# A change to a kernel

A Trainium2 kernel in raw Bass. Each change is traced through the code before it is run; then its result is given, and at the end why.

## The inputs

The reference program's inputs, by name, type and shape:

~~~text
L0_attn_a_x: float32 [16, 256, 128]
L0_attn_a_w_in: float32 [384, 128]
L0_attn_a_b_in: float32 [384]
L0_attn_a_w_out: float32 [128, 128]
L0_attn_a_b_out: float32 [128]
L0_attn_b_W_x: float32 [128, 96]
L0_attn_b_W_dt: float32 [64, 128]
L0_attn_b_b_dt: float32 [128]
L0_attn_b_A_log: float32 [128, 16]
L0_attn_b_D: float32 [128]
L0_attn_b_W_out: float32 [128, 128]
L0_attn_b_b_out: float32 [128]
L0_ffn_gate_w: float32 [128, 8]
L0_ffn_w1: float32 [8, 128, 512]
L0_ffn_w2: float32 [8, 512, 128]
~~~

## The kernel

This version passes the check below. Parts that the changes do not touch are left out, as marked.

~~~python
from contextlib import ExitStack
import concourse.bass as bass
from concourse import mybir
P = 128
F32 = mybir.dt.float32
F32R = mybir.dt.float32r
U32 = mybir.dt.uint32
I32 = mybir.dt.int32
ALU = mybir.AluOpType
ACT = mybir.ActivationFunctionType
AX = mybir.AxisListType
LN_EPS = 1e-5
SCAN_EPS = 1e-12
class Progress:
    def __init__(self, sem, events):
        self.sem, self.events, self.told = sem, events, 0
    def at(self, event, b):
        return self.sem, b * len(self.events) + (self.events.index(event) + 1)
    def done(self, event):
        assert self.events[self.told % len(self.events)] == event, (event, self.events[self.told % len(self.events)])
        self.told += 1
        return self.sem, 1
def moe_hybrid_kernel(nc, x, wqkT, wvT, b_qk, b_v, woT, b_o, W_x, W_dt, b_dt, A_logT, D_skip, W_out, b_out2,
                      gate_w, w1, w2, out):
    NSEQ, L, D = x.shape
    T = L // P
# ... lines 27 to 30 left out
    R = W_dt.shape[0]
    N = A_logT.shape[0] // D
    SCALE = float(DH) ** -0.5
    assert D == P and T == 2 and FC == 4 and E == 8 and N == 16
    HALVES = 16
    NSC = 3
    ROUNDS = H
    GS = 4
    NG = NSEQ // GS
    K = 2
    GT = GS * T
    NSLOT = GT * K
    NB = (NSLOT * P - E) // P + E
    STORES = -(-NB // 4)
    WR = 4
    SCAN_LAG, TAIL_LAG, FIN_LAG = 6, 7, 13
    STEPS = NSEQ + FIN_LAG - 3
    CONSTS = 6 + 2 * E + 24 + 3 + 3
    HG = 4
    LOW_COPY = (2, 1)
    CHUNKS = T * N * D // 512
    x_v = x.rearrange("b (c p) d -> b p c d", p=P)
    out_v = out.rearrange("b (c p) d -> b p c d", p=P)
    ctx = ExitStack()
    with ctx:
        def sb(name, shape, dt=F32):
            return ctx.enter_context(nc.sbuf_tensor(name, shape, dt))
        def bank(name):
            return ctx.enter_context(nc.psum_tensor(name, [P, 512], F32))
        def sem(name):
            return ctx.enter_context(nc.semaphore(name))
# ... lines 62 to 66 left out
        after = sb("after", [P, P])
# ... lines 68 to 80 left out
        wx_s = sb("wx_s", [P, R + 2 * N])
        wdt_s = sb("wdt_s", [R, P])
# ... lines 83 to 94 left out
        a_xnT = sb("a_xnT", [P, L])
        qk = sb("qk", [P, HG, 2, L], F32R)
# ... lines 97 to 100 left out
        attsum = sb("attsum", [P, T, H])
        s_st = sb("s_st", [P, T, 6])
        s_mv = sb("s_mv", [P, T, 2])
        s_lv = sb("s_lv", [P, T])
        s_rs = sb("s_rs", [P, T])
        u_s = sb("u_s", [P, T, P])
        uT = sb("uT", [P, L])
        dlrT = sb("dlrT", [R, L])
# ... lines 109 to 115 stand in the diff
        Pw = sb("Pw", [P, T, N * D])
        ysum = sb("ysum", [P, 4 * D])
        y_s = sb("y_s", [P, T, P])
        uD = sb("uD", [P, T, P])
        p_st = sb("p_st", [P, T, 6])
        p_mv = sb("p_mv", [P, T, 2])
        p_lv = sb("p_lv", [P, T])
        p_rs = sb("p_rs", [P, T])
        p_xnT = sb("p_xnT", [P, L])
        xnb, top, topi, eb, gbuf, pos, tw = ({} for _ in range(7))
        for ly in (1, 2):
# ... lines 127 to 140 left out
        gt = sb("gt", [P, E, E])
        nb = sb("nb", [P, E])
        iend = sb("iend", [P, E])
        ist = sb("ist", [P, E])
        posf = sb("posf", [P, NSLOT])
        le = sb("le", [P, 24, E])
        cnt = sb("cnt", [P, 24])
        stage = sb("stage", [P, NB, P])
        wring = sb("wring", [P, WR, 2, FF])
        xT = sb("xT", [P, 2, P])
        hid = sb("hid", [P, 2, FF])
        eos = sb("eos", [P, 2, 4 * P])
        wcat = nc.dram_tensor("wcat", [E, P, 2 * FF], F32).ap()
        xg = nc.dram_tensor("xg", [NB * P, P], F32).ap()
        yg = {(ly, n): nc.dram_tensor(f"yg{ly}{n}", [NB * P, P], F32).ap() for ly in (1, 2) for n in range(2)}
        xg_v = xg.rearrange("(b p) d -> p b d", p=P)
        hb = [bank("h_bank0"), bank("h_bank1")]
        eo = bank("eo_bank")
# ... lines 159 to 164 stand in the diff
        c_pool, c_dve, c_act = sem("const_pool"), sem("const_dve"), sem("const_act")
        s_xin = [sem(f"xin_loaded{n}") for n in range(NSEQ)]
        s_zero = sem("xg_zeroed")
        s_scat = sem("rows_scattered")
        s_xg = [sem(f"stage_loaded{n}") for n in range(STORES)]
        s_yg = [sem(f"rows_stored{n}") for n in range(2)]
        s_g = {(ly, n): sem(f"gathered{ly}{n}") for ly in (1, 2) for n in range(2)}
        s_out = sem("out_stored")
        rounds = range(ROUNDS)
        GROUP_HALVES = range(1, 1 + HG)
        V_HALF = 5
        ROUND_HALVES = range(3, 15)
        def attn_rounds(half):
            if half not in ROUND_HALVES:
                return range(0)
            n, k = len(ROUND_HALVES), half - ROUND_HALVES[0]
            return range(k * ROUNDS // n, (k + 1) * ROUNDS // n)
        def in_halves(group, v, score, later=0):
            events = []
            for half in range(HALVES + 1):
                if half in GROUP_HALVES:
                    events.append(f"{group}{half - 1}")
                if half == V_HALF and v:
                    events.append(v)
                events += [f"{score}{r}" for r in attn_rounds(half - later)]
            return events
        attn_dve = Progress(sem("attn_dve"), ["st0", "stats0", "stats1", "xn0", "xn"] + in_halves("qk", "v", "max")
                            + ["rz", "attsum", "o", "x1"])
        attn_act = Progress(sem("attn_act"), ["ln", "rstd", "xnT"] + in_halves("qk", None, "exp", 1) + ["oT"])
        attn_pe = Progress(sem("attn_pe"), ["xnT"] + in_halves("qk", "v", "score") + ["oT", "out"])
# ... lines 195 to 201 stand in the diff
        scan_pe = Progress(sem("scan_pe"), ["uT", "xdbl", "dpre", "R"] + [f"S{k}" for k in chunks] + ["yT", "out"])
        ORDER = ([("arg", 0), ("arg", 1), ("arg", 2)],
                 [("arg", 3), ("arg", 4), ("arg", 5), ("arg", 6), ("arg", 7), ("add", 1), ("add", 2), ("add", 3)],
                 [("add", 5), ("add", 6), ("add", 7)])
        def order_events(order):
            return [e for w, k in order for e in [f"{w}{k}"] + ([f"half{k // 4}", f"y{k // 4}"] if w == "add" and k % 4 == 3 else [])]
        scan_pool = Progress(sem("scan_pool"), ["uD", "xb"] + order_events(ORDER[0] + ORDER[1] + ORDER[2]) + ["yD"])
        ROUTE = ["diff", "hot", "sum", "rec", "w", "inc", "gt", "nb", "iend", "ist", "a1", "a2", "a3", "a4", "posf", "pos", "le", "cnt", "eb"]
        prep_dve, prep_act, prep_pe, route_dve, route_act, route_pe, comb_dve = ({} for _ in range(7))
        for ly in (1, 2):
            prep_dve[ly] = Progress(sem(f"prep{ly}_dve"), ["st0", "stats0", "stats1", "xn0", "xn", "top0", "top1", "topi"])
            prep_act[ly] = Progress(sem(f"prep{ly}_act"), ["ln", "rstd", "xnT"])
            prep_pe[ly] = Progress(sem(f"prep{ly}_pe"), ["xnT", "lg"])
            route_dve[ly] = Progress(sem(f"route{ly}_dve"), ROUTE)
            route_act[ly] = Progress(sem(f"route{ly}_act"), ["texp"])
            route_pe[ly] = Progress(sem(f"route{ly}_pe"), ["cnt"])
            comb_dve[ly] = Progress(sem(f"comb{ly}_dve"), ["k0", "x"])
        blocks = range(NB)
        run_pe = Progress(sem("run_pe"), ["T0"] + [e for b in blocks for e in [f"up{b}"] + ([f"T{b + 1}"] if b + 1 < NB else [])
                                                   + ([f"dn{b - 1}"] if b else [])] + [f"dn{NB - 1}"])
        run_act = Progress(sem("run_act"), [f"h{b}" for b in blocks])
        run_dve = Progress(sem("run_dve"), ["xT0"] + [e for b in blocks for e in ([f"xT{b + 1}"] if b + 1 < NB else [])
                                                      + ([f"eo{(b - 2) // 4}"] if b % 4 == 1 and b > 4 else [])] + [f"eo{STORES - 1}"])
        RUNS = [(1, 0), (1, 1), (2, 0), (1, 2), (2, 1), (1, 3), (2, 2), (2, 3)]
        def run_first(ly, g):
            return (4 * g + 4, 2) if ly == 1 else (4 * g + 11, 1)
        def run_events(s, phase, half):
            events = []
            for r, (ly, g) in enumerate(RUNS):
                s0, p0 = run_first(ly, g)
                k = (2 * (s - s0) + phase - p0) * HALVES + half
                events += [(r, e) for e in range(NB + 2) if int(1 + 1.9 * e) == k]
            return events
        def mp_free_after(ly, b):
            return (route_dve[ly], "a2", b // GS) if b % GS == GS - 1 else (prep_dve[ly], "topi", b)
        def has(b):
            return not isinstance(b, int) or 0 <= b < NSEQ
        def wait_latest(eng, *uses):
            for progress, event, b in uses:
                if has(b):
                    eng.wait_ge(*progress.at(event, b))
                    return
# ... lines 244 to 249 left out
        def qk_bank(g):
            return (ma, mp)[g % 2]
# ... lines 252 to 259 left out
        def _(sp):
            def load_block_weights(r, b):
                ly = RUNS[r][0]
                n = r * NB + b
                if n >= WR:
                    sp.wait_ge(*run_pe.at(f"dn{(n - WR) % NB}", (n - WR) // NB))
                e = sp.value_load(eb[ly][0:1, b:b + 1], min_val=0, max_val=E - 1)
                sp.dma_start(wring[:, n % WR].rearrange("p a f -> p (a f)"),
                             wcat[bass.ds(e, 1)].rearrange("o p f -> p (o f)")).then_inc(w_ring[n % WR], 16)
            def load_stage(r, j):
                if j == 0:
                    sp.wait_ge(s_scat, 16 * NSLOT * (r + 1))
                    if r:
                        sp.wait_ge(*run_pe.at(f"T{NB - 1}", r - 1))
                n = slice(4 * j, min(4 * j + 4, NB))
                sp.dma_start(stage[:, n], xg_v[:, n]).then_inc(s_xg[j], 16)
            def store_rows(r, j):
                ly, g = RUNS[r]
                if j == 0 and g >= 2:
                    sp.wait_ge(*comb_dve[ly].at("x", GS * (g - 2) + GS - 1))
                sp.wait_ge(*run_dve.at(f"eo{j}", r))
                n = min(4, NB - 4 * j)
                sp.dma_start(yg[ly, g % 2].rearrange("(b p) d -> p b d", p=P)[:, 4 * j:4 * j + n],
                             eos[:, j % 2, 0:n * P].rearrange("p (b d) -> p b d", d=P)).then_inc(s_yg[j % 2], 16)
            sp.dma_start(X[:, 0], x_v[0]).then_inc(s_xin[0], 16)
            for dst, src in ((wqk_s, wqkT), (wv_s, wvT), (bqk_s, b_qk), (wo_s, woT)):
                sp.dma_start(dst[:], src).then_inc(w_attn, 16)
            for dst, src in ((bv_s, b_v), (bo_s, b_o)):
                sp.dma_start(dst[:], src.partition_broadcast(P)).then_inc(w_attn, 16)
            sp.dma_start(gate_s[:], gate_w).then_inc(w_gate, 16)
            for b in range(1, NSEQ):
                sp.dma_start(X[:, b], x_v[b]).then_inc(s_xin[b], 16)
            for e in range(E):
                sp.dma_start(wcat[e][:, 0:FF], w1[e]).then_inc(w_cat, 16)
                sp.dma_start(wcat[e][:, FF:2 * FF].rearrange("f (k d) -> f k d", k=FC),
                             w2[e].rearrange("(k f) d -> f k d", f=P)).then_inc(w_cat, 16)
            sp.wait_ge(c_pool, CONSTS)
            sp.dma_start(xg_v, stage[:]).then_inc(s_zero, 16)
            sp.wait_ge(w_cat, 16 * 2 * E)
            sp.wait_ge(s_zero, 16)
            for r, (ly, g) in enumerate(RUNS):
                sp.wait_ge(*route_dve[ly].at("eb", g))
                for b in range(WR):
                    load_block_weights(r, b)
                for j in range(STORES):
                    load_stage(r, j)
                for b in range(WR, NB):
                    load_block_weights(r, b)
                    if b % 4 == 3 and b >= 7:
                        store_rows(r, (b - 7) // 4)
                for j in range((NB - 8) // 4 + 1, STORES):
                    store_rows(r, j)
            sp.wait_ge(s_out, 16 * NSEQ)
        W_ATTN = 16 * 6
        W_SCAN = 16 * 7
        @block.gpsimd
        def _(pool):
            for dst, src in ((wx_s, W_x), (wdt_s, W_dt), (wout_s, W_out)):
                pool.dma_start(dst[:], src).then_inc(w_scan, 16)
            for dst, src in ((bdt_s, b_dt), (Abc, A_logT), (D_s, D_skip), (bout_s, b_out2)):
                pool.dma_start(dst[:], src.partition_broadcast(P)).then_inc(w_scan, 16)
# ... lines 321 to 343 left out
            def attn_residual(b):
                pool.wait_ge(s_xin[b], 16)
                pool.wait_ge(*attn_dve.at("xn", b))
                pool.tensor_tensor(X[:, b], X[:, b], bo_s[:].unsqueeze(1).broadcast_to([P, T, P]),
                                   ALU.add).then_inc(*attn_pool.done("xb"))
            def scan_exponents(b, k):
                c, s, _ = quarter(k)
                if k == 0:
                    pool.wait_ge(*scan_act.at("R", b))
                if k < SLOTS:
                    wait_latest(pool, (scan_dve, f"P{k + SLOTS}", b - 1))
                else:
                    pool.wait_ge(*scan_dve.at(f"P{k - SLOTS}", b))
                pool.tensor_tensor(exp_slot(k).rearrange("p (n d) -> p n d", d=D), Rs[:, c].unsqueeze(1).broadcast_to([P, 4, D]),
                                   Abc[:, s].rearrange("p (n d) -> p n d", d=D), ALU.mult).then_inc(*scan_pool.done(f"arg{k}"))
            def scan_sum(b, k):
                c = k // 4
                pool.wait_ge(*scan_dve.at(f"X{k}", b))
# ... lines 362 to 383 left out
            def scan_rest(b):
                pool.wait_ge(*scan_dve.at("u", b))
                wait_latest(pool, (scan_pool, "yD", b - 1))
                pool.tensor_tensor(uD[:], u_s[:], D_s[:].unsqueeze(1).broadcast_to([P, T, P]),
                                   ALU.mult).then_inc(*scan_pool.done("uD"))
                pool.tensor_tensor(X[:, b], X[:, b], bout_s[:].unsqueeze(1).broadcast_to([P, T, P]),
                                   ALU.add).then_inc(*scan_pool.done("xb"))
            def scan_skip(b):
                pool.wait_ge(*scan_pool.at("y1", b))
                pool.tensor_tensor(y_s[:], y_s[:], uD[:], ALU.add).then_inc(*scan_pool.done("yD"))
            def scatter_rows(ly, g):
                r = RUNS.index((ly, g))
                pool.wait_ge(*route_dve[ly].at("pos", g))
                if r:
                    for j in range(STORES):
                        pool.wait_ge(s_xg[j], 16 * r)
                else:
                    pool.wait_ge(s_zero, 16)
                for n in range(NSLOT):
                    pool.indirect_dma_start(xg, bass.IndirectOffsetOnAxis(ap=pos[ly][:, g % 2, n:n + 1], axis=0),
                                            xnb[ly][:, n // K], None).then_inc(s_scat, 16)
            def gather_rows(ly, b):
                g = b // GS
                r = RUNS.index((ly, g))
                for n in range(2):
                    pool.wait_ge(s_yg[n], 16 * (STORES // 2) * (r + 1))
                wait_latest(pool, (comb_dve[ly], "x", b - 2))
                for c in range(T):
                    for k in range(K):
                        n = ((b % GS) * T + c) * K + k
                        pool.indirect_dma_start(gbuf[ly][:, b % 2, c, k], None, yg[ly, g % 2],
                                                bass.IndirectOffsetOnAxis(ap=pos[ly][:, g % 2, n:n + 1], axis=0)).then_inc(s_g[ly, b % 2], 16)
            def phase1(s):
# ... lines 417 to 424 left out
                if has(s - SCAN_LAG):
                    gather_rows(1, s - SCAN_LAG)
# ... lines 427 to 431 left out
                if s == 0:
                    pool.wait_ge(c_act, 1)
                    pool.tensor_scalar(Abc[:], Abc[:], -1.0, None, ALU.mult).then_inc(c_pool, 1)
                    pool.wait_ge(c_pool, CONSTS + 1)
            def phase2(s):
                front = s - SCAN_LAG
# ... lines 438 to 445 left out
        def _(act):
# ... lines 447 to 453 left out
            def attn_xnT(b):
                act.wait_ge(*attn_pe.at("xnT", b))
                act.activation(a_xnT[:], ma[:, 0:L], ACT.Copy).then_inc(*attn_act.done("xnT"))
            def attn_qk(b, g):
# ... lines 458 to 460 left out
                for n in range(2):
                    last = act.activation(qk[:, g, n, :], qk_bank(g)[:, n * L:(n + 1) * L], ACT.Identity, bias=bqk_m[:, g, n:n + 1],
                                          scale=copy_rows[:, LOW_COPY[n]:LOW_COPY[n] + 1])
                last.then_inc(*attn_act.done(f"qk{g}"))
            def attn_exp(b, r):
                act.wait_ge(*attn_dve.at(f"max{r}", b))
                for c in range(T):
                    last = act.activation(sc[r % NSC][:, c * L:(c + 1) * L], sc[r % NSC][:, c * L:(c + 1) * L], ACT.Exp, bias=nmx[:, c, r:r + 1],
                                          accum_out=Z[:, c, r:r + 1])
                last.then_inc(*attn_act.done(f"exp{r}"))
            def attn_oT(b):
                act.wait_ge(*attn_pe.at("oT", b))
                act.activation(a_xnT[:], mp[:, 0:L], ACT.Copy).then_inc(*attn_act.done("oT"))
            def scan_uT(b):
                act.wait_ge(*scan_pe.at("uT", b))
                act.activation(uT[:], ma[:, 0:L], ACT.Copy).then_inc(*scan_act.done("uT"))
            def scan_xdbl(b):
                act.wait_ge(*scan_pe.at("xdbl", b))
                act.activation(dlrT[:], ma[0:R, 0:L], ACT.Copy).then_inc(*scan_act.done("dlr"))
                act.activation(bc[:], ma[:, L:L + T * 2 * N].rearrange("p (c n) -> p c n", c=T),
                               ACT.Copy).then_inc(*scan_act.done("bc"))
            def scan_softplus(b):
                act.wait_ge(*scan_dve.at("dneg", b))
                act.activation(dneg[:], dneg[:], ACT.Exp).then_inc(*scan_act.done("exp"))
                act.wait_ge(*scan_act.at("exp", b))
                act.activation(dneg[:], dneg[:], ACT.Ln, bias=ones[:, 0:1]).then_inc(*scan_act.done("log"))
            def scan_R(b):
                act.wait_ge(*scan_pe.at("R", b))
                act.activation(Rs[:], ma[:, 0:T * P].rearrange("p (c d) -> p c d", c=T),
                               ACT.Copy).then_inc(*scan_act.done("R"))
            def scan_E(b, k):
                act.wait_ge(*scan_pool.at(f"arg{k}", b))
                act.activation(exp_slot(k), exp_slot(k), ACT.Exp).then_inc(*scan_act.done(f"E{k}"))
            def scan_L(b, k):
                act.wait_ge(*scan_act.at(f"E{k}", b))
# ... lines 496 to 500 left out
                act.activation(rec_slot(k), exp_slot(k), ACT.Ln, bias=scan_eps[:]).then_inc(*scan_act.done(f"L{k}"))
            def scan_r(b, k):
                act.wait_ge(*scan_act.at(f"L{k}", b))
                act.activation(rec_slot(k), rec_slot(k), ACT.Exp, scale=-1.0).then_inc(*scan_act.done(f"r{k}"))
            def scan_exps(b, k):
                if k < CHUNKS:
                    scan_E(b, k)
                    scan_L(b, k)
                    scan_r(b, k)
            def scan_yT(b):
                act.wait_ge(*scan_pe.at("yT", b))
                act.activation(uT[:], mp[:, 0:L], ACT.Copy).then_inc(*scan_act.done("yT"))
            def prep_xnT(ly, b):
                act.wait_ge(*prep_pe[ly].at("xnT", b))
                act.activation(p_xnT[:], mp[:, 0:L], ACT.Copy).then_inc(*prep_act[ly].done("xnT"))
            def route_exp(ly, g):
                act.wait_ge(*route_dve[ly].at("diff", g))
                act.activation(texp[:], tdiff[:], ACT.Exp).then_inc(*route_act[ly].done("texp"))
            def hidden(r, b):
                act.wait_ge(*run_pe.at(f"up{b}", r))
                act.activation(hid[:, b % 2], hb[b % 2][:], ACT.Relu).then_inc(*run_act.done(f"h{b}"))
            def run_half(s, phase, half):
                for r, e in run_events(s, phase, half):
                    if 1 <= e <= NB:
                        hidden(r, e - 1)
# ... lines 526 to 533 stand in the diff
                        attn_xnT(a)
                    if half in GROUP_HALVES and has(a):
                        attn_qk(a, half - 1)
                    if half == 5 and has(tail):
                        scan_yT(tail)
                    if half == 7 and has(tail):
                        rstd(prep_act[2], prep_dve[2], tail, p_mv, p_lv, p_rs)
                    if half == 8 and has(tail):
# ... lines 542 to 547 left out
                    if half < HALVES:
                        run_half(s, 1, half)
            def phase2(s):
                a, front = s, s - SCAN_LAG
                for half in range(HALVES + 1):
# ... lines 553 to 555 left out
                    if half == 2 and has(front):
                        rstd(scan_act, scan_dve, front, s_mv, s_lv, s_rs)
# ... lines 558 to 562 left out
                        scan_xdbl(front)
                    if half == 5 and has(a):
                        rstd(prep_act[1], prep_dve[1], a, p_mv, p_lv, p_rs)
                    if half == 6 and has(a):
                        prep_xnT(1, a)
                    if half == 6 and has(front):
                        scan_softplus(front)
                    if half == 8 and has(front):
# ... lines 571 to 577 stand in the diff
                    if half < HALVES:
                        run_half(s, 2, half)
                if has(s - FIN_LAG):
                    for b in range(s - FIN_LAG, NSEQ if s == STEPS - 1 else s - FIN_LAG + 1):
                        act.wait_ge(*comb_dve[2].at("x", b))
                        act.dma_start(out_v[b], X[:, b]).then_inc(s_out, 16)
            run(phase1, phase2)
        @block.vector
        def _(dve):
# ... lines 587 to 590 left out
            dve.tensor_scalar(wqk_s[:, :, 0, :], wqk_s[:, :, 0, :], SCALE, None, ALU.mult).then_inc(c_dve, 1)
            dve.tensor_scalar(bqk_s[:, :, 0], bqk_s[:, :, 0], SCALE, None, ALU.mult).then_inc(c_dve, 1)
            dve.wait_ge(c_dve, 3)
            for n in range(2):
                r = LOW_COPY[n]
                dve.tensor_scalar(bqk_m[:, :, n], bqk_s[:, :, n], copy_rows[:, r:r + 1], None, ALU.mult).then_inc(c_dve, 1)
# ... lines 597 to 604 left out
            def normalise(progress, act_progress, b, mv, rs, dst, events):
                dve.wait_ge(*act_progress.at("rstd", b))
                for c in range(T):
                    dve.tensor_scalar(dst[:, c, :], X[:, b, c, :], mv[:, c, 0:1], rs[:, c:c + 1], ALU.subtract,
                                      ALU.mult).then_inc(*progress.done(events[c]))
            def attn_stats(b):
                dve.wait_ge(s_xin[b], 16)
                stats(attn_dve, b, a_st, a_mv)
            def attn_norm(b):
                normalise(attn_dve, attn_act, b, a_mv, a_rs, a_xn, ("xn0", "xn"))
            def attn_qk(b, g):
                dve.wait_ge(*attn_act.at(f"qk{g}", b))
                for n in range(2):
                    last = dve.scalar_tensor_tensor(out=qk[:, g, n, :], in0=qk_bank(g)[:, n * L:(n + 1) * L],
                                                    scalar=bqk_s[:, g, n:n + 1], in1=qk[:, g, n, :].bitcast(F32), op0=ALU.add,
                                                    op1=ALU.subtract)
                last.then_inc(*attn_dve.done(f"qk{g}"))
            def attn_v(b):
                dve.wait_ge(*attn_pe.at("v", b))
                dve.tensor_tensor(v_s[:], ma[:, 0:T * P].rearrange("p (c d) -> p c d", c=T),
                                  bv_s[:].unsqueeze(1).broadcast_to([P, T, P]), ALU.add).then_inc(*attn_dve.done("v"))
            def attn_max(b, r):
                dve.wait_ge(*attn_pe.at(f"score{r}", b))
                dve.tensor_reduce(nmx[:, :, r], sc[r % NSC][:].rearrange("p (c m) -> p c m", c=T), AX.X, ALU.max,
                                  negate=True).then_inc(*attn_dve.done(f"max{r}"))
            def attn_out(b):
                dve.wait_ge(*attn_act.at(f"exp{ROUNDS - 1}", b))
                dve.reciprocal(rz[:], Z[:]).then_inc(*attn_dve.done("rz"))
                dve.wait_ge(*attn_dve.at("rz", b))
                dve.tensor_tensor(attsum[:], Z[:], rz[:], ALU.mult).then_inc(*attn_dve.done("attsum"))
                dve.wait_ge(*attn_dve.at("attsum", b))
                dve.tensor_tensor(v_s[:].rearrange("p c (h d) -> p (c h) d", d=DH), v_s[:].rearrange("p c (h d) -> p (c h) d", d=DH),
                                  attsum[:].rearrange("p c h -> p (c h)").unsqueeze(2).broadcast_to([P, T * H, DH]),
                                  ALU.mult).then_inc(*attn_dve.done("o"))
            def attn_add(b):
                dve.wait_ge(*attn_pe.at("out", b))
                dve.wait_ge(*attn_pool.at("xb", b))
                dve.tensor_tensor(X[:, b], mp[:, 0:T * P].rearrange("p (c d) -> p c d", c=T), X[:, b],
                                  ALU.add).then_inc(*attn_dve.done("x1"))
            def scan_stats(b):
                dve.wait_ge(*comb_dve[1].at("x", b))
                stats(scan_dve, b, s_st, s_mv)
            def scan_norm(b):
                normalise(scan_dve, scan_act, b, s_mv, s_rs, u_s, ("u0", "u"))
            def scan_dpre(b):
                dve.wait_ge(*scan_pe.at("dpre", b))
                dve.tensor_tensor(delta[:], ma[:, 0:T * P].rearrange("p (c d) -> p c d", c=T),
                                  bdt_s[:].unsqueeze(1).broadcast_to([P, T, P]), ALU.add).then_inc(*scan_dve.done("dpre"))
                dve.wait_ge(*scan_dve.at("dpre", b))
                dve.scalar_tensor_tensor(out=dneg[:], in0=delta[:], scalar=-1.0, in1=delta[:], op0=ALU.mult,
                                         op1=ALU.min).then_inc(*scan_dve.done("dneg"))
            def scan_delta(b):
# ... lines 657 to 664 stand in the diff
                if k == 0:
                    dve.wait_ge(*scan_dve.at("du", b))
                    wait_latest(dve, (scan_pe, f"S{CHUNKS - 1}", b - 1))
                for n in states:
                    e = exp_slot(k)[:, (n % 4) * D:(n % 4 + 1) * D]
                    last = dve.scalar_tensor_tensor(out=Pw[:, c, n * D:(n + 1) * D], in0=e, scalar=bc[:, c, n:n + 1], in1=du[:, c, :], op0=ALU.mult, op1=ALU.mult)
                last.then_inc(*scan_dve.done(f"P{k}"))
            def scan_weigh(b, k):
                c, _, states = quarter(k)
                dve.wait_ge(*scan_pe.at(f"S{k}", b))
                dve.wait_ge(*scan_act.at(f"r{k}", b))
                for n in states:
                    s = slice((n % 4) * D, (n % 4 + 1) * D)
                    last = dve.scalar_tensor_tensor(out=rec_slot(k)[:, s], in0=sc[k % NSC][:, s], scalar=bc[:, c, N + n:N + n + 1],
                                                    in1=rec_slot(k)[:, s], op0=ALU.mult, op1=ALU.mult)
                last.then_inc(*scan_dve.done(f"X{k}"))
            def scan_add(b):
                dve.wait_ge(*scan_pe.at("out", b))
                dve.wait_ge(*scan_pool.at("xb", b))
                dve.tensor_tensor(X[:, b], mp[:, 0:T * P].rearrange("p (c d) -> p c d", c=T), X[:, b],
                                  ALU.add).then_inc(*scan_dve.done("x3"))
            def prep_stats(ly, b):
                dve.wait_ge(*(attn_dve.at("x1", b) if ly == 1 else scan_dve.at("x3", b)))
# ... lines 688 to 693 left out
            def prep_top(ly, b):
# ... lines 695 to 697 left out
                for c in range(T):
                    dve.max(top[ly][:, q * T + c, :], mp[:, L + c * E:L + (c + 1) * E]).then_inc(*pr.done(f"top{c}"))
                dve.wait_ge(*pr.at("top1", b))
                dve.memset(tick[:, 2:3], 0.0)
                for c in range(T):
                    last = dve.max_index(topi[ly][:, q * T + c, :], top[ly][:, q * T + c, :], mp[:, L + c * E:L + (c + 1) * E])
# ... lines 704 to 711 left out
            def route_weights(ly, g):
# ... lines 713 to 718 left out
                dve.tensor_tensor(tw[ly][:, g % 2], texp[:], trec[:].unsqueeze(2).broadcast_to([P, GT, K]), ALU.mult).then_inc(*ro.done("w"))
            def route_slots(ly, g):
# ... lines 721 to 724 left out
                dve.tensor_tensor_scan(inc[:].rearrange("p e j -> p (e j)"), seg[:].rearrange("p e j -> p (e j)"), mp[:, n:2 * n],
                                       0.0, ALU.mult, ALU.add).then_inc(*ro.done("inc"))
# ... lines 727 to 732 left out
                dve.tensor_tensor_scan(iend[:], ones[:, 0:E], nb[:], 0.0, ALU.mult, ALU.add).then_inc(*ro.done("iend"))
# ... lines 734 to 739 left out
                dve.scalar_tensor_tensor(out=rk[:], in0=ist[:].unsqueeze(2).broadcast_to([P, E, NSLOT]), scalar=float(P), in1=rk[:],
                                         op0=ALU.mult, op1=ALU.add).then_inc(*ro.done("a3"))
            def route_rows(ly, g):
                ro = route_dve[ly]
                dve.wait_ge(*ro.at("a3", g))
                dve.tensor_tensor(rk[:], rk[:], hot[:], ALU.mult).then_inc(*ro.done("a4"))
# ... lines 746 to 754 left out
                if g:
                    dve.wait_ge(*run_pe.at(f"dn{NB - 1}", RUNS.index((ly, g - 1))))
                dve.tensor_scalar(eb[ly][:], cnt[:], float(E - 1), None, ALU.min).then_inc(*ro.done("eb"))
            def combine(ly, b):
                cd, g = comb_dve[ly], b // GS
                dve.wait_ge(s_g[ly, b % 2], 16 * T * K * (b // 2 + 1))
                dve.wait_ge(*(attn_dve.at("x1", b) if ly == 1 else scan_dve.at("x3", b)))
                for k in range(K):
                    if k:
                        dve.wait_ge(*cd.at("k0", b))
                    for c in range(T):
                        last = dve.scalar_tensor_tensor(out=X[:, b, c], in0=gbuf[ly][:, b % 2, c, k], scalar=tw[ly][:, g % 2, (b % GS) * T + c, k:k + 1],
                                                        in1=X[:, b, c], op0=ALU.mult, op1=ALU.add)
                    last.then_inc(*cd.done("k0" if k == 0 else "x"))
            def block_xT(r, b):
                dve.wait_ge(*run_pe.at(f"T{b}", r))
                dve.tensor_copy(xT[:, b % 2], hb[b % 2][:, 0:P]).then_inc(*run_dve.done(f"xT{b}"))
            def block_out(r, j):
                b = min(4 * j + 3, NB - 1)
                dve.wait_ge(*run_pe.at(f"dn{b}", r))
                if j < 2:
                    if r:
                        dve.wait_ge(s_yg[j % 2], 16 * (STORES // 2) * r)
                else:
                    dve.wait_ge(s_yg[j % 2], 16 * ((STORES // 2) * r + j // 2))
                n = (b - 4 * j + 1) * P
                dve.tensor_copy(eos[:, j % 2, 0:n], eo[:, 0:n]).then_inc(*run_dve.done(f"eo{j}"))
            def run_half(s, phase, half):
                for r, e in run_events(s, phase, half):
                    if e < NB:
                        block_xT(r, e)
                    if e % 4 == 2 and e > 5:
                        block_out(r, (e - 3) // 4)
                    if e == NB + 1:
                        block_out(r, STORES - 1)
            def phase1(s):
                a, tail = s, s - TAIL_LAG
                for half in range(HALVES + 1):
                    if half == 0 and a == 0:
                        attn_stats(0)
# ... lines 795 to 802 stand in the diff
                        attn_v(a)
                    if half == 6 and has(tail):
                        scan_add(tail)
                        prep_stats(2, tail)
                    if half == 7 and has(tail):
                        prep_norm(2, tail)
                    if half == 9 and has(tail):
# ... lines 810 to 820 left out
                    if half < HALVES:
                        run_half(s, 1, half)
                    if half == HALVES and has(a):
                        attn_out(a)
            def phase2(s):
                a, front = s, s - SCAN_LAG
                for half in range(HALVES + 1):
# ... lines 828 to 840 left out
                        prep_top(1, a)
                    if half == 7 and has(a + 1):
                        attn_norm(a + 1)
                    if half == 8 and has(a) and a % GS == GS - 1:
                        route_hot(1, a // GS)
                    if half == 10 and has(a) and a % GS == GS - 1:
                        route_weights(1, a // GS)
# ... lines 848 to 856 stand in the diff
                    if half == 8 and has(s - FIN_LAG):
                        for b in range(s - FIN_LAG, NSEQ if s == STEPS - 1 else s - FIN_LAG + 1):
                            combine(2, b)
                    if half < HALVES:
                        run_half(s, 2, half)
                    if half == 5 and has(a + 1):
                        attn_stats(a + 1)
            run(phase1, phase2)
        @block.tensor
        def _(pe):
# ... lines 867 to 870 left out
            pe.wait_ge(w_gate, 16)
            def transposes(dst, src, progress, event):
                for c in range(T):
                    last = pe.transpose(dst[:, c * P:(c + 1) * P], src[:, c, :], ident[:])
                last.then_inc(*progress.done(event))
            def token_products(dst, srcT, w, progress, event):
                for c in range(T):
# ... lines 878 to 884 stand in the diff
                if g == 0:
                    pe.wait_ge(*attn_act.at("xnT", b))
                elif g == 1:
                    if b:
                        pe.wait_ge(*Progress.at(*mp_free_after(1, b - 1)))
                else:
                    pe.wait_ge(*attn_dve.at(f"qk{g - 2}", b))
                for n in range(2):
                    last = pe.matmul(qk_bank(g)[:, n * L:(n + 1) * L], wqk_s[:, g, n, :], a_xnT[:], start=True, stop=True)
                last.then_inc(*attn_pe.done(f"qk{g}"))
            def attn_v(b):
                pe.wait_ge(*attn_dve.at(f"qk{HG - 2}", b))
                token_products(ma, a_xnT, wv_s, attn_pe, "v")
            def attn_score(b, r):
                g, j = r // HG, r % HG
                if j == 0:
                    pe.wait_ge(*attn_dve.at(f"qk{g}", b))
                if r >= NSC:
                    pe.wait_ge(*attn_act.at(f"exp{r - NSC}", b))
                else:
                    wait_latest(pe, (scan_dve, f"X{last_chunk[r]}", b - TAIL_LAG), (attn_act, f"exp{last_round[r]}", b - 1))
                rows = slice(32 * j, 32 * j + 3 * DH)
                for c in range(T):
                    last = pe.matmul(sc[r % NSC][:, c * L:(c + 1) * L], qk[rows, g, 0, c * P:(c + 1) * P], qk[rows, g, 1, :],
                                     start=True, stop=True)
                last.then_inc(*attn_pe.done(f"score{r}"))
            def attn_oT(b):
                if has(b - TAIL_LAG):
                    pe.wait_ge(*Progress.at(*mp_free_after(2, b - TAIL_LAG)))
                pe.wait_ge(*attn_dve.at("o", b))
                transposes(mp, v_s, attn_pe, "oT")
            def attn_proj(b):
# ... lines 917 to 923 stand in the diff
                pe.wait_ge(*scan_act.at("uT", b))
                pe.matmul(ma[0:R, 0:L], wx_s[:, 0:R], uT[:], start=True, stop=True)
                for c in range(T):
                    o = L + c * 2 * N
                    last = pe.matmul(ma[:, o:o + 2 * N], uT[:, c * P:(c + 1) * P], wx_s[:, R:R + 2 * N], start=True, stop=True)
                last.then_inc(*scan_pe.done("xdbl"))
            def scan_dpre(b):
                pe.wait_ge(*scan_act.at("bc", b))
                token_products(ma, dlrT, wdt_s, scan_pe, "dpre")
            def scan_R(b):
                pe.wait_ge(*scan_dve.at("delta", b))
                pe.matmul(ma[:, 0:P], after[:], delta[:, 0, :], start=True, stop=False)
                pe.matmul(ma[:, 0:P], ones[:], delta[:, 1, :], start=False, stop=True)
                pe.matmul(ma[:, P:2 * P], after[:], delta[:, 1, :], start=True, stop=True).then_inc(*scan_pe.done("R"))
            def scan_sums(b, k):
                c, s, _ = quarter(k)
                pe.wait_ge(*scan_dve.at(f"P{k}", b))
                if k >= NSC:
                    pe.wait_ge(*scan_dve.at(f"X{k - NSC}", b))
                else:
                    wait_latest(pe, (attn_act, f"exp{last_round[k]}", b + SCAN_LAG), (scan_dve, f"X{last_chunk[k]}", b - 1))
# ... lines 945 to 950 left out
            def scan_yT(b):
                if has(b + TAIL_LAG):
                    pe.wait_ge(*attn_dve.at(f"qk{HG - 1}", b + TAIL_LAG))
# ... lines 954 to 959 left out
            def scan_proj(b):
                pe.wait_ge(*scan_act.at("yT", b))
# ... lines 962 to 966 left out
            def prep_logits(ly, b):
                pe.wait_ge(*prep_act[ly].at("xnT", b))
                for c in range(T):
                    last = pe.matmul(mp[:, L + c * E:L + (c + 1) * E], p_xnT[:, c * P:(c + 1) * P], gate_s[:], start=True, stop=True)
# ... lines 971 to 977 left out
            def block_T(r, b):
                if b % 4 == 0:
                    pe.wait_ge(s_xg[b // 4], 16 * (r + 1))
                if b >= 2:
                    pe.wait_ge(*run_act.at(f"h{b - 2}", r))
                elif r:
                    pe.wait_ge(*run_act.at(f"h{NB - 2 + (b + NB) % 2}", r - 1))
                pe.transpose(hb[b % 2][:, 0:P], stage[:, b], ident[:]).then_inc(*run_pe.done(f"T{b}"))
            def block_up(r, b):
                n = r * NB + b
                pe.wait_ge(*run_dve.at(f"xT{b}", r))
                pe.wait_ge(w_ring[n % WR], 16 * (n // WR + 1))
                for k in range(FC):
                    f = slice(k * P, (k + 1) * P)
                    last = pe.matmul(hb[b % 2][:, f], wring[:, n % WR, 0, f], xT[:, b % 2], start=True, stop=True)
                last.then_inc(*run_pe.done(f"up{b}"))
            def block_down(r, b):
                n = r * NB + b
                pe.wait_ge(*run_act.at(f"h{b}", r))
                if b % 4 == 0:
                    if b:
                        pe.wait_ge(*run_dve.at(f"eo{b // 4 - 1}", r))
                    elif r:
                        pe.wait_ge(*run_dve.at(f"eo{STORES - 1}", r - 1))
                o = (b % 4) * P
                for k in range(FC):
                    f = slice(k * P, (k + 1) * P)
                    last = pe.matmul(eo[:, o:o + P], hid[:, b % 2, f], wring[:, n % WR, 1, f], start=(k == 0), stop=(k == FC - 1))
                last.then_inc(*run_pe.done(f"dn{b}"))
            def run_half(s, phase, half):
                for r, e in run_events(s, phase, half):
                    if e == 0:
                        block_T(r, 0)
                    elif e <= NB:
                        block_up(r, e - 1)
                        if e < NB:
# ... lines 1014 to 1016 left out
                    else:
                        block_down(r, NB - 1)
            def phase1(s):
                a, tail = s, s - TAIL_LAG
                for half in range(HALVES):
# ... lines 1022 to 1043 left out
            def phase2(s):
                a, front = s, s - SCAN_LAG
                for half in range(HALVES):
# ... lines 1047 to 1070 left out
def kernel(**inputs):
# ... lines 1072 to 1076 left out
    D = a["L0_attn_a_x"].shape[-1]
# ... lines 1078 to 1109 left out
~~~

## The check

Each version is built for the chip and then run in the instruction-level simulator with its race detector on. The run must end, and the outputs must be finite and agree with the reference within bounds. A version can fail by a data race, a semaphore race, a deadlock, NaN or inf, wrong values, a read of memory that it has not written, or a refusal by the build. The simulator fills memory that was never written with NaN and refuses most reads of bytes that still belong to an earlier tile.

## Change 1, to the kernel above

~~~diff
--- before.py
+++ after.py
@@ -109,7 +109,6 @@
         bc = sb("bc", [P, T, 2 * N])
         dneg = sb("dneg", [P, T, P])
         delta = sb("delta", [P, T, P])
-        du = sb("du", [P, T, P])
         Rs = sb("Rs", [P, T, P])
         SLOTS, REC_SLOTS = 4, 6
         rings = sb("rings", [P, SLOTS + REC_SLOTS, 4 * D])
@@ -159,6 +158,7 @@
         sc = [bank(f"sc_bank{n}") for n in range(NSC)]
         ma = bank("mix_bank")
         mp = bank("prep_bank")
+        du = ma[:, L:].rearrange("p (c d) -> p c d", c=T)
         w_attn, w_scan, w_gate = (sem(f"w_{n}") for n in ("attn", "scan", "gate"))
         w_cat = sem("w_cat")
         w_ring = [sem(f"w_ring{n}") for n in range(WR)]
@@ -195,7 +195,7 @@
         attn_pool = Progress(sem("attn_pool"), ["xb"])
         chunks = range(CHUNKS)
         scan_dve = Progress(sem("scan_dve"), ["st0", "stats0", "stats1", "u0", "u", "dpre", "dneg", "delta", "du", "P0", "P1", "P2",
-                                              "X0", "P3", "X1", "P4", "X2", "P5", "X3", "P6", "X4", "P7", "X5", "X6", "X7",
+                                              "X0", "P3", "X1", "P4", "X2", "P5", "X3", "P6", "P7", "X4", "X5", "X6", "X7",
                                               "x3"])
         scan_act = Progress(sem("scan_act"), ["ln", "rstd", "uT", "dlr", "bc", "exp", "log", "R", "E0", "L0", "r0"]
                             + [e for k in range(1, CHUNKS) for e in (f"E{k}", f"L{k}", f"r{k}")] + ["yT"])
@@ -526,8 +526,6 @@
             def phase1(s):
                 a, tail, front = s, s - TAIL_LAG, s - SCAN_LAG
                 for half in range(HALVES + 1):
-                    if half <= 1 and has(tail):
-                        scan_exps(tail, 7 + half)
                     if half == 0 and has(a):
                         if a == 0:
                             rstd(attn_act, attn_dve, 0, a_mv, a_lv, a_rs)
@@ -571,7 +569,7 @@
                         scan_R(front)
                     if half == 9 and has(a) and a % GS == GS - 1:
                         route_exp(1, a // GS)
-                    if 9 <= half < HALVES and has(front):
+                    if 9 <= half and has(front):
                         scan_exps(front, half - 9)
                     if half == 7 and has(a + 1):
                         rstd(attn_act, attn_dve, a + 1, a_mv, a_lv, a_rs)
@@ -657,8 +655,10 @@
                 dve.wait_ge(*scan_act.at("log", b))
                 dve.scalar_tensor_tensor(out=delta[:], in0=delta[:], scalar=0.0, in1=dneg[:], op0=ALU.max,
                                          op1=ALU.add).then_inc(*scan_dve.done("delta"))
+            def scan_du(b):
                 dve.wait_ge(*scan_dve.at("delta", b))
-                dve.tensor_tensor(du[:], delta[:], u_s[:], ALU.mult).then_inc(*scan_dve.done("du"))
+                dve.wait_ge(*scan_act.at("R", b))
+                dve.tensor_tensor(du, delta[:], u_s[:], ALU.mult).then_inc(*scan_dve.done("du"))
             def scan_inputs(b, k):
                 c, _, states = quarter(k)
                 dve.wait_ge(*scan_act.at(f"L{k}", b))
@@ -795,8 +795,6 @@
                         attn_norm(0)
                     if half < 4 and has(tail):
                         scan_weigh(tail, 4 + half)
-                    if half == 0 and has(tail):
-                        scan_inputs(tail, 7)
                     if half in GROUP_HALVES and has(a):
                         attn_qk(a, half - 1)
                     if half == V_HALF and has(a):
@@ -848,9 +846,11 @@
                         route_slots(1, a // GS)
                     if half == 11 and has(a) and a % GS == GS - 1:
                         route_rows(1, a // GS)
+                    if half == 8 and has(front):
+                        scan_du(front)
                     if 12 <= half < HALVES and has(front):
                         scan_weigh(front, half - 12)
-                    if 9 <= half < HALVES and has(front):
+                    if 9 <= half and has(front):
                         scan_inputs(front, half - 9)
                     if half == 6 and has(front):
                         scan_delta(front)
@@ -878,7 +878,7 @@
                     last = pe.matmul(dst[:, c * P:(c + 1) * P], srcT[:, c * P:(c + 1) * P], w[:], start=True, stop=True)
                 last.then_inc(*progress.done(event))
             def attn_xnT(b):
-                wait_latest(pe, (scan_act, "R", b - SCAN_LAG - 1), (attn_dve, "v", b - 1))
+                wait_latest(pe, (scan_dve, f"P{CHUNKS - 1}", b - SCAN_LAG - 1), (attn_dve, "v", b - 1))
                 pe.wait_ge(*attn_dve.at("xn", b))
                 transposes(ma, a_xn, attn_pe, "xnT")
             def attn_qk(b, g):
@@ -917,7 +917,7 @@
                 pe.wait_ge(*attn_act.at("oT", b))
                 token_products(mp, a_xnT, wo_s, attn_pe, "out")
             def scan_uT(b):
-                wait_latest(pe, (attn_dve, "v", b + SCAN_LAG), (scan_act, "R", b - 1))
+                wait_latest(pe, (attn_dve, "v", b + SCAN_LAG), (scan_dve, f"P{CHUNKS - 1}", b - 1))
                 pe.wait_ge(*scan_dve.at("u", b))
                 transposes(ma, u_s, scan_pe, "uT")
             def scan_xdbl(b):
~~~

### Trace

1. Hunks in order.
 - `du = sb(...)` is removed.
 - `du = ma[:, L:].rearrange(...)` places it in mix_bank, columns 256..511.
 - `scan_dve` lists P7 before X4.
 - ACT's phase1 `scan_exps(tail, 7 + half)` is removed, and its phase2 range becomes `9 <= half`, so half 16 is included.
 - `scan_du` is split from `scan_delta` and also waits on `scan_act` "R".
 - DVE's phase1 `scan_inputs(tail, 7)` is removed, `scan_du` is added at half 8, and `scan_inputs` reaches half 16.
 - PE's `attn_xnT` and `scan_uT` wait on P7 in place of R.

2. Shapes and legality. T=2, P=128, L=256, so `ma[:, 256:512]` is 256 fp32 columns, viewed as [128, 2, 128]. That matches delta and u_s. The bank is [P, 512] F32, so the view ends at its edge. `ma` and T are both defined above the line. `dve.tensor_tensor(du, delta[:], u_s[:], ...)` has two SBUF inputs, both starting at partition 0, and a 4-byte PSUM output. In `scan_inputs`, in0 is an exp slot in SBUF, the scalar `bc[:, c, n:n + 1]` is SBUF and in1 `du[:, c, :]` is PSUM. The Trainium skill (PSUM) allows VectorE one PSUM tensor input, and there is exactly one. The Pool engine, which may not touch PSUM, has no printed use of du.

3. Event order on DVE. CHUNKS = 2*16*128/512 = 8. Phase2 of a step gives: half 6 delta, half 8 du, half 9 P0, 10 P1, 11 P2, 12 X0 P3, 13 X1 P4, 14 X2 P5, 15 X3 P6, 16 P7. The weigh range stops at `half < HALVES`. The next phase1, where tail is the old front, gives X4 at half 0 and X5, X6, X7 at halves 1 to 3, then x3 at half 6. The new list reads "X3", "P6", "P7", "X4", "X5", "X6", "X7", "x3", so `done` asserts the right names. Waits go by name through `at`, so the changed index carries over.

4. Event order on ACT. Half 9 gives k=0 and half 16 gives k=7: E7, L7, r7. The removed phase1 call issued k=7 at half 0 and k=8 at half 1, the latter stopped by `if k < CHUNKS`. All eight chunks are still issued once, before yT at half 5. Both ACT and DVE loop `range(HALVES + 1)` in phase2, so half 16 exists.

5. Does du overwrite live bytes of ma? Columns 256..319 hold the B/C product from `scan_xdbl`; ACT copies them out at "bc". PE's dpre waits on bc, DVE's delta follows dpre, PE's R waits on delta, ACT's R waits on PE's R. `scan_du` holds `dve.wait_ge(*scan_act.at("R", b))`, so both the bc read and the Rs read of columns 0..255 have completed. The PE writes of dpre and R are complete too. The du write therefore has mix_bank alone.

6. Who next touches mix_bank while P0..P7 read it? The skill counts any two-engine overlap in a bank and quadrant as a collision, even at different columns. The printed users are attention's xnT, qk0, qk2 and v, and the scan's uT, xdbl, dpre and R.
 - First trips: `attn_xnT(b)` for b=1..6 has b-7 negative and waits v(b-1); no du exists before step 6.
 - At b=7, it waits P7 of 0, the scan of step 6's phase2. At b=15, it waits P7 of 8.
 - The second candidate v(b-1) is implied: P7(b-7) follows R(b-7), hence uT(b-7), which waits v(b-1).
 - `scan_uT(b)` for b=0..9 waits v(b+6), whose xnT(b+6) already waited P7(b-1) when b≥1. For b=10..15 it waits P7(b-1) directly.
 - qk and v writes follow xnT through ACT's a_xnT copy.
 Every later writer is behind P7, whose semaphore comes from the last of its four instructions on the in-order DVE queue.

7. Same-engine reads. du reads delta after an explicit wait on "delta". P0 waits "du", and P1..P7 follow on the same queue. The next writers of delta (dpre of b+1) and u_s (normalise of b+1) are later DVE instructions and come after P7 has consumed du.

8. Can the new P7 wait on PE close a cycle? P7 needs L7, and ahead of it on the DVE queue X3 and P6. L7 needs E7, E7 needs arg7, and arg7 waits P3 from half 12. On Pool arg7 stands directly after arg6 in ORDER[1], and arg6 was already needed by P6. X3 needs S3, which must lie ahead of `attn_xnT(a+1)` on PE. PE's phase bodies are left out. ACT copies xnT at phase1 half 0 and X3 falls in phase2 half 15; the printed lines show nothing that puts xnT of the next step ahead of S3.

9. L7 overwrites a ring slot. With six rec slots, chunk 7 presumably reuses chunk 1's; the waiting lines 496 to 500 are left out. X0..X3 all stand before P7 on DVE, and ACT's L6→L7 order is unchanged; only the output DMA, and possibly unseen half-16 work, moved behind it. A wait on add1 to add3 can thus be met before half 16 ends.

10. Does S7, or the reuse of exp slots, rely on X4 before P7? `scan_sums` waits both P7 and X{7-3}=X4 by name. `scan_exponents` for k<4 waits P{k+4} of b-1, which does not concern X4. `scan_weigh` for X4 waits S4 and r4; S4 needs P4 and X1. Neither is after P7. No proxy is broken in the printed lines.

11. Could `scan_du` at half 8 stall DVE against ACT's `scan_R`, also at half 8? ACT's earlier items wait on DVE work of half 7 or less: stats(a+1) at half 5, dneg before delta at half 6. PE's R needs delta from half 6. The expert run is the remaining link: PE's dn{b} with b%4==0 waits eo, which DVE issues after `scan_du` if the halves coincide. NB = 2040//128 + 8 = 23. The events e=6, 10, 14, 18, 22 give k = 12, 20, 27, 35, 42. For layer 1, phase2 halves are 12, 11 (27 is phase1), 3 and 10 at most; for layer 2, phase2 halves are 4 and 11. None is 8. Correction: for layer 1, k=27 lies in phase1, so its phase2 halves are 12, 3 and 10; the conclusion stands. `route_hot` stands before `scan_du` in half 8, so PE's count is not held up.

12. Weighing. No certain fault was found. The riskiest access is DVE's P reads of mix_bank up to half 16 against the next attention transposes; `wait_latest(pe, (scan_dve, f"P{CHUNKS - 1}", b - SCAN_LAG - 1), ...)` closes it. The residual risk is a deadlock through the unseen PE order or the unseen L7 wait. The forecast is a pass.

Verdict before the run: it passes the check (chance of passing: 85 in 100).

### Result

The version passed the check. It also gave the right result on a Trainium2 chip.

## Why change 1 passed

A near version failed with a data race:

~~~text
PsumBankConflict: PSUM bank conflict (core 0): DVE WRITE(eo_bank) and the earlier PE WRITE(eo_bank) both use PSUM bank 2, partitions 0-31, and nothing orders them: the earlier instruction is PE instruction #768 and engine DVE is only synchronized with PE instructions through #759.
Prior Instruction I-13560 :  PE Matmult out=[dt.float32@eo_bank_set+128:[[512, 128], [1, 128]]] in=[dt.float32@wring_set+896:[[4096, 128], [1, 128]], dt.float32@hid_set+896:[[1024, 128], [1, 128]]] start_tensor_calc=False stop_tensor_calc=True tile_size=(128, 128) tile_position=(0, 0)  update:S[run_pe]++1
[cut]
~~~

From that version to this one (the hunks that bear on the fault; 15 others are left out):

~~~diff
--- before.py
+++ after.py
@@ -156,8 +156,8 @@
         hb = [bank("h_bank0"), bank("h_bank1")]
         eo = bank("eo_bank")
-        du = eo[:, 2 * P:].rearrange("p (c d) -> p c d", c=T)
         sc = [bank(f"sc_bank{n}") for n in range(NSC)]
         ma = bank("mix_bank")
         mp = bank("prep_bank")
+        du = ma[:, L:].rearrange("p (c d) -> p c d", c=T)
         w_attn, w_scan, w_gate = (sem(f"w_{n}") for n in ("attn", "scan", "gate"))
         w_cat = sem("w_cat")
@@ -659,5 +656,7 @@
                 dve.scalar_tensor_tensor(out=delta[:], in0=delta[:], scalar=0.0, in1=dneg[:], op0=ALU.max,
                                          op1=ALU.add).then_inc(*scan_dve.done("delta"))
+            def scan_du(b):
                 dve.wait_ge(*scan_dve.at("delta", b))
+                dve.wait_ge(*scan_act.at("R", b))
                 dve.tensor_tensor(du, delta[:], u_s[:], ALU.mult).then_inc(*scan_dve.done("du"))
             def scan_inputs(b, k):
@@ -850,7 +847,9 @@
                     if half == 11 and has(a) and a % GS == GS - 1:
                         route_rows(1, a // GS)
+                    if half == 8 and has(front):
+                        scan_du(front)
                     if 12 <= half < HALVES and has(front):
                         scan_weigh(front, half - 12)
-                    if 9 <= half < HALVES and has(front):
+                    if 9 <= half and has(front):
                         scan_inputs(front, half - 9)
                     if half == 6 and has(front):
@@ -880,5 +879,5 @@
                 last.then_inc(*progress.done(event))
             def attn_xnT(b):
-                wait_latest(pe, (scan_act, "R", b - SCAN_LAG - 1), (attn_dve, "v", b - 1))
+                wait_latest(pe, (scan_dve, f"P{CHUNKS - 1}", b - SCAN_LAG - 1), (attn_dve, "v", b - 1))
                 pe.wait_ge(*attn_dve.at("xn", b))
                 transposes(ma, a_xn, attn_pe, "xnT")
@@ -919,5 +918,5 @@
                 token_products(mp, a_xnT, wo_s, attn_pe, "out")
             def scan_uT(b):
-                wait_latest(pe, (attn_dve, "v", b + SCAN_LAG), (scan_act, "R", b - 1))
+                wait_latest(pe, (attn_dve, "v", b + SCAN_LAG), (scan_dve, f"P{CHUNKS - 1}", b - 1))
                 pe.wait_ge(*scan_dve.at("u", b))
                 transposes(ma, u_s, scan_pe, "uT")
~~~

The place most easily broken is the bank that now holds `du`. Mix_bank serves attention and scan by turns, and `du` keeps it occupied from `scan_du` until the last `P7` read.

The start is closed by `dve.wait_ge(*scan_act.at("R", b))`: ACT has then read the `R` product, the last of the scan's own uses of the bank. The end is closed by the two `wait_latest` lines of `attn_xnT` and `scan_uT`, which now name `(scan_dve, f"P{CHUNKS - 1}", ...)`. Issuing `P7` at half 16 of the same phase2 puts it ahead of the next attention's `attn_qk` and `attn_v` on the DVE queue.

The near version put `du = eo[:, 2 * P:]` in the expert output bank and wrote it after waiting for `delta` only. The only DVE write to `eo_bank` in that code is `du`; PE #768, which increments `run_pe` and writes columns from 128, is the end of a `block_down`. DVE was synchronized only through #759. Disjoint columns do not help: the PSUM page and the message both count by bank and quadrant. The later diff moves `du` to a bank whose users are ordered against it.

The trace in hindsight. The forecast was right. Steps 5 and 6 decided it.

Step 11 is false in "The expert run is the remaining link: PE's dn{b} with b%4==0 waits eo": `block_up` also waits on `xT`, and e=4 (k=8) and e=21 (k=40) put `xT4` and `xT21` in phase2 half 8 of layer 1, after `scan_du`. Their consumers come at e=5 and e=22, halves 10. Its eo list also omits e=24, k=46, layer 1 phase2 half 14. The conclusion stands.

Steps 8 and 9 rested on left-out lines: the PE phase bodies and the wait in `scan_L`; "presumably" in step 9 is a guess. The pass settles both deadlock doubts for this schedule. The chip run gave the right result.

To carry over. When a tensor moves into a PSUM bank that other stages share, check that its first write waits for the bank's last earlier user, and that every later user waits for the tensor's last read; separate columns do not order two engines.
